# A change to a kernel

A Trainium2 kernel in raw Bass. Each change is traced through the code before it is run; then its result is given, and at the end why.

## The kernel

This version passes the check below. Parts that the changes do not touch are left out, as marked.

~~~python
from contextlib import ExitStack
import concourse.bass as bass
from concourse import mybir
F32 = mybir.dt.float32
F32R = mybir.dt.float32r
BF16 = mybir.dt.bfloat16
I32 = mybir.dt.int32
U32 = mybir.dt.uint32
ALU = mybir.AluOpType
ACT = mybir.ActivationFunctionType
AX = mybir.AxisListType
P = 128
TOPK = 2
LORA_SCALING = 2.0
ROUTED_SCALE = 2.5
def adaln_moe(nc, x, cond, w_base, b_base, lora_a, lora_b, gate_w, w_gate, w_up, w_down,
              sw_gate, sw_up, sw_down, out):
    NB, SEQ, D = x.shape
    E, RANK, _ = lora_a.shape
    F = w_gate.shape[2]
    T = NB * SEQ
    NT = T // P
    K = D // P
    ER = E * RANK
    NS = sw_gate.shape[1] // F
    NE = E + NS
    FULL = F // P
    REST = F - FULL * P
    FC = FULL + 1
    NBLK = (TOPK * T + E * (P - 1)) // P
# ... lines 31 to 41 stand in the diff
    x1_dram = nc.dram_tensor("x1_rows", (T, D), F32, kind="Internal").ap()
    y_dram = nc.dram_tensor("y_slots", (NBLK * P, D), F32, kind="Internal").ap()
    base_dram = nc.dram_tensor("base_rows", (NPRE * P, D), F32, kind="Internal").ap()
    with ExitStack() as ctx:
        def sb(name, shape, dt=F32, where=ctx):
            return where.enter_context(nc.sbuf_tensor(name, shape, dt))
        def sem(name):
# ... lines 49 to 59 stand in the diff
        top_w = [sb(f"top_w{c}", [P, NT]) for c in range(TOPK)]
# ... lines 61 to 66 stand in the diff
            b_h = sb("b_h", [P, DX], F32R, proj)
# ... lines 68 to 74 stand in the diff
            with ExitStack() as raw:
                base_raw = sb("base_raw", [P, K, D], F32, raw)
                a_raw = sb("a_raw", [P, D], F32, raw)
                b_raw = sb("b_raw", [P, K, ER], F32, raw)
                g_raw = sb("g_raw", [E, D], F32, raw)
                gate_t = sb("gate_t", [P, K, E], F32, raw)
# ... lines 81 to 93 stand in the diff
            res = [sb(f"res{i}", [P, D], F32, ffn) for i in range(2)]
            with ExitStack() as route:
                R3 = [P, NT, E]
                with ExitStack() as math:
                    prob = sb("prob", R3, F32, math)
                    prob2 = sb("prob2", R3, F32, math)
# ... lines 100 to 116 stand in the diff
                bbase = sb("bbase", [P, E], F32, route)
                slot_f = sb("slot_f", [P, TOPK, NT], F32, route)
# ... lines 119 to 141 stand in the diff
        s_tx, s_txh, s_txl = sem("s_tx"), sem("s_txh"), sem("s_txl")
        s_main, s_hw, s_thw = sem("s_main"), sem("s_hw"), sem("s_thw")
        s_hwh, s_hwl = sem("s_hwh"), sem("s_hwl")
        s_p, s_x1, s_lg = sem("s_p"), sem("s_x1"), sem("s_lg")
        s_x1st = [sem(f"s_x1st{i}") for i in range(2)]
        s_r, s_exp, s_exp_in, s_gz = sem("s_r"), sem("s_exp"), sem("s_exp_in"), sem("s_gz")
        s_mark, s_rank = sem("s_mark"), sem("s_rank")
        s_hot = sem("s_hot")
        s_perm, s_routed = sem("s_perm"), sem("s_routed")
        def ffn_sems(tag):
            names = "row rt rth rtl G U act g gT gTh gTl D y".split()
            return {n: [sem(f"{tag}_{n}{i}") for i in range(2)] if n == "row" else sem(f"{tag}_{n}")
                    for n in names}
        fp, fe, fs = ffn_sems("pre"), ffn_sems("ex"), ffn_sems("post")
        s_yst = [sem(f"s_yst{i}") for i in range(2)]
        s_idx = sem("s_idx")
        s_bres = [sem(f"s_bres{i}") for i in range(2)]
        s_bout = [sem(f"s_bout{i}") for i in range(2)]
        s_res = [sem(f"s_res{i}") for i in range(2)]
# ... lines 161 to 167 stand in the diff
        def known(i, below):
            return isinstance(i, int) and i < below
# ... lines 170 to 173 left out
        def turns(eng, lo, hi, step, n=2, after=None):
            count = (hi - lo) // n
            if count:
                with eng.Fori(0, count) as j:
                    for u in range(n):
                        step(j * n + (lo + u), (lo + u) % n)
                        if after:
                            after(j, u)
            for i in range(lo + n * count, hi):
# ... lines 183 to 206 stand in the diff
            for c in range(TOPK):
                v.tensor_scalar(row_hot[c][buf][:], iota_row[:], row_of[:, c, bass.ds(t, 1)], None, ALU.is_equal)
# ... lines 209 to 212 left out
        def _(sp):
            sp.dma_start(g_raw[:], gate_w).then_inc(s_cw, 16)
            sp.dma_start(base_raw[:], w_base.rearrange("(k p) c -> p k c", p=P)).then_inc(s_cw, 16)
            sp.dma_start(a_raw[:], lora_a.rearrange("e r c -> (e r) c")).then_inc(s_cw, 16)
# ... lines 217 to 219 left out
            sp.dma_start(bias[:, 0:D], b_base.rearrange("(a o) -> a o", a=1).broadcast_to([P, D])).then_inc(s_cw, 16)
            for k in range(K):
                sp.dma_start(b_col[:, k:k + 1], b_base[k * P:(k + 1) * P].rearrange("(p a) -> p a", a=1)
                             ).then_inc(s_cw, 16)
            for h in range(2):
# ... lines 225 to 272 stand in the diff
                sp.dma_start(rows[par][:], x1_dram[bass.ds(t * P, P), :]).then_inc(s["row"][par], 16)
            def load_res(t, par, done):
                sp.dma_start(res[par][:], x_rows[bass.ds(t * P, P), :]).then_inc(done[par], 16)
# ... lines 276 to 283 stand in the diff
                store_base(t - 2, par)
                load_res(t, par, s_bres)
            turns(sp, 2, NPRE, step_p)
            store_base(NPRE - 2, NPRE % 2)
            store_base(NPRE - 1, (NPRE - 1) % 2)
            def store_y(i, par):
# ... lines 290 to 304 stand in the diff
                load_res(t, t % 2, s_res)
# ... lines 306 to 325 stand in the diff
            def link(ins):
                n_pool[0] += 1
                ins.then_inc(s_pool, 1)
                pool.wait_ge(s_pool, n_pool[0])
            def before_dma():
                pool.tensor_tensor(spare[0:1, 1:2], spare[0:1, 0:1], spare[0:1, 0:1], ALU.add)
            link(pool.memset(spare[:], 0.0))
# ... lines 333 to 349 stand in the diff
            pool.iota(step128[:], pattern=[[P, NT]], base=0, channel_multiplier=0, **small)
            pool.iota(iota_row[:], pattern=[[1, P]], base=0, channel_multiplier=0, **small)
# ... lines 352 to 356 left out
                                    pattern=[[1, P]], channel_multiplier=-1))
            link(pool.memset(upto[:], 1.0))
# ... lines 359 to 364 stand in the diff
                if not known(i, 2):
                    pool.wait_ge(fe["rt"], i - 1)
                pool.tensor_copy(idx[par][:], perm_i[:, bass.ds(i, 1)]).then_inc(s_idx, 1)
# ... lines 368 to 375 left out
            pool.wait_ge(s_yst[0], 16 * ((NBLK + 1) // 2))
            pool.wait_ge(s_yst[1], 16 * (NBLK // 2))
            def gather_y(t, count, to, to_idx, counted, landed):
                for c in range(TOPK):
                    pool.tensor_copy(to_idx[c][:], slot_i[:, c, bass.ds(t, 1)]).then_inc(counted, 1)
                    pool.wait_ge(counted, count + (c + 1))
                    before_dma()
                    pool.indirect_dma_start(to[c][:], None, y_dram,
                                            bass.IndirectOffsetOnAxis(ap=to_idx[c][:, 0:1], axis=0)
                                            ).then_inc(landed, 16)
            def gather_late(t, par):
                if not known(t, NPRE + 2):
# ... lines 388 to 401 stand in the diff
        def pe_turn_g(pe, s, i):
            pe.wait_ge(s["g"], i + 1)
            for c in range(FC):
                mm = pe.transpose(TB[:, c * P:(c + 1) * P], g[:, c * P:(c + 1) * P], ident[:])
            mm.then_inc(s["gT"], 1)
        def pe_gate_up(pe, s, e, rows_ready):
            pe.wait_ge(s["rth"], rows_ready)
            pe.wait_ge(s["rtl"], rows_ready)
            for b, c, name in ((GB, 0, "G"), (UB, F, "U")):
                for k in range(K):
                    wh = gu_h[:, bass.ds(e, 1), k, c:c + F].rearrange("p e f -> p (e f)")
                    wl = gu_l[:, bass.ds(e, 1), k, c:c + F].rearrange("p e f -> p (e f)")
                    mm = three_pass(pe, b[:, 0:F], rt_h[:, k * P:(k + 1) * P], rt_l[:, k * P:(k + 1) * P],
                                    wh, wl, k == 0, k == K - 1)
                mm.then_inc(s[name], 1)
        def pe_turn_rows(pe, s, i, par):
            pe.wait_ge(s["row"][par], half_of(i, par) * 16 + 16)
            for k in range(K):
                mm = pe.transpose(XB[:, k * P:(k + 1) * P], rows[par][:, k * P:(k + 1) * P], ident[:])
            mm.then_inc(s["rt"], 1)
# ... lines 422 to 451 left out
        def dve_rows(v, s, i):
            v.wait_ge(s["rth"], i + 1)
            v.tensor_tensor(rt_l[:], XB[:, 0:D], rt_h[:].bitcast(F32), ALU.subtract).then_inc(s["rtl"], 1)
        def pe_shared(pe, s, u, par, last=False, early=None, late=None):
# ... lines 456 to 474 left out
        def act_shared(sc, s, u, last=False):
            if not known(u, 1):
                act_gt(sc, s, u * 2 - 1)
            act_silu(sc, s, u * 2)
            act_gt(sc, s, u * 2)
            act_silu(sc, s, u * 2 + 1)
            if not last:
                act_rows(sc, s, u + 1)
        @block.tensor
        def _(pe):
# ... lines 485 to 501 left out
            for o in range(K):
                mm = pe.matmul(bank[4][:, 0:E], b_col[:, o:o + 1].broadcast_to([P, P]), gate_t[:, o, :],
# ... lines 504 to 512 stand in the diff
                    pe.wait_ge(s_txh, i + 1)
                    pe.wait_ge(s_txl, i + 1)
                    if not known(i, 4):
                        pe.wait_ge(s_lg, i - 3)
                mm = three_pass(pe, MAIN[par][:, 0:DX + ER], xt_h[par % 2][:, k * P:(k + 1) * P],
                                xt_l[par % 2][:, k * P:(k + 1) * P], wa_h[:, k, :], wa_l[:, k, :],
                                k == 0, k == K - 1)
                if k == K - 1:
                    mm.then_inc(s_main, 1)
            def turn_hw(i):
                pe.wait_ge(s_hw, i + 1)
                pe.transpose(THW[:, 0:P], hw[:], ident[:]).then_inc(s_thw, 1)
# ... lines 525 to 529 left out
            def step(i, par):
                main(i, par, 0)
# ... lines 532 to 538 stand in the diff
            pe.wait_ge(s_cwh, 1)
            pe.wait_ge(s_cwl, 1)
            turn_x(0, 0)
            for i in range(4):
                step(i, i)
# ... lines 544 to 549 stand in the diff
                pe.wait_ge(s_mark, 1)
                W = (NT + 1) * E
                pe.matmul(RANK_B[:, 0:W], tri[:], mark[:].rearrange("p t e -> p (t e)"), start=True, stop=True)
                for t in range(NT):
                    src = mark[:, t:t + 1, :].broadcast_to([P, NT - t, E])
                    mm = pe.matmul(RANK_B[:, (t + 1) * E:W], ones[:], src, start=False, stop=(t == NT - 1),
                                   skip_group_check=True)
                mm.then_inc(s_rank, 1)
            def perm(t, buf):
                pe.wait_ge(s_hot, t + 1)
                for c in range(TOPK):
                    mm = pe.matmul(PERM_B[:, 0:NBLKP], row_hot[c][buf][:], blk_hot[c][buf][:],
                                   start=isinstance(t, int) and t == 0 and c == 0,
                                   stop=isinstance(t, int) and t == NT - 1 and c == TOPK - 1)
                mm.then_inc(s_perm, 1)
            def perm_a(u):
                perm((u - HOT0) * 4, 0)
                perm((u - HOT0) * 4 + 1, 1)
            def perm_b(u):
# ... lines 569 to 585 stand in the diff
            def expert_of(i):
                return pe.value_load(blk_e[0:1, bass.ds(i, 1)], min_val=NS, max_val=NE - 1)
# ... lines 588 to 591 left out
            def e_step(i, par, e_prev, e):
                pe_turn_g(pe, fe, i - 1)
                pe_gate_up(pe, fe, e, i + 1)
                if not (isinstance(i, int) and i == NBLK - 1):
                    pe_turn_rows(pe, fe, i + 1, 1 - par)
                e_down(i - 1, e_prev)
            e0, e1 = expert_of(0), expert_of(1)
            pe.wait_ge(fp["y"], NPRE)
            pe_turn_rows(pe, fe, 0, 0)
# ... lines 601 to 611 stand in the diff
            e_down(NBLK - 1, eb)
            n = NT - NPRE
            pe.wait_ge(fe["y"], NBLK)
# ... lines 615 to 617 left out
            pe_shared(pe, fs, n - 1, (n - 1) % 2, last=True)
# ... lines 619 to 624 stand in the diff
            sc.copy(gate_t[:].rearrange("p k e -> p (k e)"), bank[3][:, 0:K * E]).then_inc(s_gate, 1)
# ... lines 626 to 629 left out
            sc.copy(b_h[:], bank[2][:, 0:DX]).then_inc(s_cwh, 1)
            def a_x(i, par):
                sc.wait_ge(s_tx, i + 1)
                if not known(i, 2):
                    sc.wait_ge(s_main, i - 1)
                sc.copy(xt_h[par % 2][:], TX[:, 0:D]).then_inc(s_txh, 1)
# ... lines 636 to 671 stand in the diff
                sc.wait_ge(s_bout[p], 16 * (NPRE // 2))
            def e_y(i, par):
                sc.wait_ge(fe["D"], i + 1)
                if not known(i, 2):
                    sc.wait_ge(s_yst[par], half_of(i, par) * 16)
                sc.copy(y_sb[par][:], YB[:, 0:D]).then_inc(fe["y"], 1)
            def e_step(i, par):
                act_gt(sc, fe, i - 1)
                act_silu(sc, fe, i)
                if not (isinstance(i, int) and i == NBLK - 1):
                    act_rows(sc, fe, i + 1)
                e_y(i - 1, 1 - par)
# ... lines 684 to 699 left out
        def _(v):
# ... lines 701 to 703 left out
            v.tensor_tensor(b_l[:], bank[2][:, 0:DX], b_h[:].bitcast(F32), ALU.subtract).then_inc(s_cwl, 1)
            def v_x(i, par):
                v.wait_ge(s_txh, i + 1)
                v.tensor_tensor(xt_l[par % 2][:], TX[:, 0:D], xt_h[par % 2][:].bitcast(F32),
                                ALU.subtract).then_inc(s_txl, 1)
            def v_hw(i, par):
                v.wait_ge(s_main, i + 1)
                w = w_tok[:, bass.ds(i, 1), :].rearrange("p t (e r) -> p (t e) r", r=1).broadcast_to([P, E, RANK])
                v.scalar_tensor_tensor(out=hw[:].rearrange("p (e r) -> p e r", e=E),
                                       in0=MAIN[par][:, DX:DX + ER].rearrange("p (e r) -> p e r", e=E),
                                       scalar=LORA_SCALING, in1=w, op0=ALU.mult, op1=ALU.mult).then_inc(s_hw, 1)
            def v_hwl(i):
                v.wait_ge(s_hwh, i + 1)
# ... lines 717 to 725 stand in the diff
                if not known(i, 1):
                    v_hwl(i - 1)
                if not (isinstance(i, int) and i + 1 >= NT):
                    v_x(i + 1, par + 1)
                v_hw(i, par)
                if not known(i, 1):
                    v_x1(i - 1, (par - 1) % 4)
            v_x(0, 0)
            for i in range(4):
                step(i, i)
# ... lines 736 to 741 stand in the diff
                count[0] += 1
                ins.then_inc(s_r, 1)
                v.wait_ge(s_r, count[0])
            def over_e(a):
# ... lines 746 to 751 stand in the diff
                yield "exp"
# ... lines 753 to 797 left out
                yield link(v.tensor_tensor(blk_cmp[:],
                                           iota_blk[0:1, :].rearrange("p (b o) -> p b o", o=1)
                                           .broadcast_to([1, NBLKP, E]),
# ... lines 801 to 808 stand in the diff
                    if next(todo, None) == "exp":
                        break
            def final(s, u, par, counted):
                v.wait_ge(s["D"], u * 2 + 2)
                if not known(u, 2):
                    v.wait_ge(counted[par], half_of(u, par) * 16)
                v.tensor_tensor(y_sb[par][:], YB[:, 0:D], res[par][:], ALU.add).then_inc(s["y"], 1)
            def shared(s, u, par, counted, last=False, mid=None, end=None):
                if not known(u, 1):
                    dve_gt(v, s, u * 2 - 1)
                dve_g(v, s, u * 2)
                if not known(u, 1):
                    final(s, u - 1, 1 - par, counted)
                if mid:
                    mid()
                dve_gt(v, s, u * 2)
                dve_g(v, s, u * 2 + 1)
                if not last:
                    dve_rows(v, s, u + 1)
                if end:
                    end()
            def base_tile(u, par, last=False, mid=None, end=None):
                shared(fp, u, par, s_bout, last, mid, end)
# ... lines 832 to 855 stand in the diff
                dve_g(v, fe, i)
                if not (isinstance(i, int) and i == NBLK - 1):
                    dve_rows(v, fe, i + 1)
# ... lines 859 to 865 left out
            def add_picks(to, picks, t, counted, n):
                for c in range(TOPK):
                    v.scalar_tensor_tensor(out=to[:], in0=picks[c][:], scalar=top_w[c][:, bass.ds(t, 1)],
# ... lines 869 to 894 stand in the diff
def kernel(**inputs):
# ... lines 896 to 909 left out
~~~

## The check

Each version is built for the chip and then run in the instruction-level simulator with its race detector on. The run must end, and the outputs must be finite and agree with the reference within bounds. A version can fail by a data race, a semaphore race, a deadlock, NaN or inf, wrong values, a read of memory that it has not written, or a refusal by the build. The simulator fills memory that was never written with NaN and refuses most reads of bytes that still belong to an earlier tile.

## Change 1, to the kernel above

~~~diff
--- before.py
+++ after.py
@@ -31,11 +31,12 @@
     NBLKP = NBLK + NBLK % 2
     DX = D + E
     HOT0 = 4
-    NPRE = HOT0 + NT // 4
+    HOT1 = HOT0 + NT // 4
+    NPRE = HOT1 + 2
     FIN_A = 3 * NPRE - NT + 2
     RANK_AT = 2
     MATH = 6
-    assert NPRE % 2 == 0 and FIN_A % 2 == 0 and FIN_A >= 2 and NPRE > FIN_A
+    assert HOT1 % 2 == 0 and NPRE % 2 == 0 and FIN_A % 2 == 0 and FIN_A >= 2 and NPRE > FIN_A
     assert SEQ * 2 == P and K == 2 and ER == P and NS == 2 and E == 8 and REST > 0
     x_rows = x.rearrange("b s d -> (b s) d")
     out_rows = out.rearrange("b s d -> (b s) d")
@@ -49,11 +50,12 @@
             return ctx.enter_context(nc.semaphore(name))
         bank = [ctx.enter_context(nc.psum_tensor(f"bank{i}", [P, 512], F32)) for i in range(8)]
         gu_h = sb("gu_h", [P, NE, K, 2 * F], F32R)
+        dn_h = sb("dn_h", [P, NE, FC, D], F32R)
+        with ExitStack() as own:
+            gu_own = sb("gu_own", [P, NE, K, 2 * F], F32, own)
+            dn_own = sb("dn_own", [P, NE, FC, D], F32, own)
         gu_l = sb("gu_l", [P, NE, K, 2 * F], F32R)
-        dn_h = sb("dn_h", [P, NE, FC, D], F32R)
         dn_l = sb("dn_l", [P, NE, FC, D], F32R)
-        gu_raw = sb("gu_raw", [P, K, 2 * F])
-        dn_raw = sb("dn_raw", [P, FC, D])
         ident = sb("ident", [P, P])
         spare = sb("spare", [1, 4])
         logits = sb("logits", [P, NT, E])
@@ -61,6 +63,21 @@
         slot_i = sb("slot_i", [P, TOPK, NT], I32)
         perm_i = sb("perm_i", [P, NBLKP], I32)
         blk_e = sb("blk_e", [1, NBLKP], I32)
+        blk_pack = sb("blk_pack", [1, NBLKP], I32)
+        rows = [sb(f"rows{i}", [P, D]) for i in range(2)]
+        rt_h = sb("rt_h", [P, D], F32R)
+        rt_l = sb("rt_l", [P, D], F32R)
+        act = sb("act", [P, F])
+        g = sb("g", [P, FC * P])
+        down_e = sb("down_e", [P, E])
+        tri = sb("tri", [P, P], BF16)
+        ones = sb("ones", [P, P], BF16)
+        step128 = sb("step128", [P, NT])
+        upto = sb("upto", [P, E, E])
+        iota_row = sb("iota_row", [P, P])
+        iota_blk = sb("iota_blk", [P, NBLKP])
+        tok_id = sb("tok_id", [P, NT])
+        mark = sb("mark", [P, NT + 1, E], BF16)
         with ExitStack() as proj:
             wa_h = sb("wa_h", [P, K, DX + ER], F32R, proj)
             wa_l = sb("wa_l", [P, K, DX + ER], F32R, proj)
@@ -68,7 +85,7 @@
             b_l = sb("b_l", [P, DX], F32R, proj)
             bias = sb("bias", [P, DX], F32, proj)
             w_tok = sb("w_tok", [P, NT, E], F32, proj)
-            xin = [sb(f"xin{i}", [P, D], F32, proj) for i in range(2)]
+            xin = [sb(f"xin{i}", [P, 2, D], F32, proj) for i in range(2)]
             hw = sb("hw", [P, ER], F32, proj)
             hw_h = sb("hw_h", [P, P], F32R, proj)
             hw_l = sb("hw_l", [P, P], F32R, proj)
@@ -81,13 +98,8 @@
                 b_col = sb("b_col", [P, K], F32, raw)
             xt_h = [sb(f"xt_h{i}", [P, D], F32R, proj) for i in range(2)]
             xt_l = [sb(f"xt_l{i}", [P, D], F32R, proj) for i in range(2)]
-            x1 = [sb(f"x1_{i}", [P, D], F32, proj) for i in range(2)]
+            x1 = [sb(f"x1_{i}", [P, 2, D], F32, proj) for i in range(2)]
         with ExitStack() as ffn:
-            rows = [sb(f"rows{i}", [P, D], F32, ffn) for i in range(2)]
-            rt_h = sb("rt_h", [P, D], F32R, ffn)
-            rt_l = sb("rt_l", [P, D], F32R, ffn)
-            act = sb("act", [P, F], F32, ffn)
-            g = sb("g", [P, FC * P], F32, ffn)
             gt_h = sb("gt_h", [P, FC * P], F32R, ffn)
             gt_l = sb("gt_l", [P, FC * P], F32R, ffn)
             y_sb = [sb(f"y_sb{i}", [P, D], F32, ffn) for i in range(2)]
@@ -100,17 +112,11 @@
                     pos = sb("pos", R3, F32, math)
                     tmp = sb("tmp", R3, BF16, math)
                     hot = [sb(f"hot{c}", R3, BF16, math) for c in range(TOPK)]
-                    mark = sb("mark", [P, NT + 1, E], BF16, math)
                     over = sb("over", [P, E, NT], BF16, math)
                 row_hot = [[sb(f"row_hot{c}_{i}", [P, P], F32R, route) for i in range(4)] for c in range(TOPK)]
                 blk_hot = [[sb(f"blk_hot{c}_{i}", [P, NBLKP], F32R, route) for i in range(4)] for c in range(TOPK)]
                 red = sb("red", [P, NT], F32, route)
                 top_v = [sb(f"top_v{c}", [P, NT], F32, route) for c in range(TOPK)]
-                down_e = sb("down_e", [P, E], F32, route)
-                tri = sb("tri", [P, P], BF16, route)
-                ones = sb("ones", [P, P], BF16, route)
-                step128 = sb("step128", [P, NT], F32, route)
-                upto = sb("upto", [P, E, E], F32, route)
                 ee = sb("ee", [P, E, E], F32, route)
                 nb = sb("nb", [P, E], F32, route)
                 bend = sb("bend", [P, E], F32, route)
@@ -119,23 +125,21 @@
                 part_i = sb("part_i", [P, TOPK, NT], I32, route)
                 blk_of = sb("blk_of", [P, TOPK, NT], F32, route)
                 row_of = sb("row_of", [P, TOPK, NT], F32, route)
-                iota_row = sb("iota_row", [P, P], F32, route)
-                iota_blk = sb("iota_blk", [P, NBLKP], F32, route)
-                tok_id = sb("tok_id", [P, NT], F32, route)
                 blk_cmp = sb("blk_cmp", [1, NBLKP, E], BF16, route)
                 blk_ef = sb("blk_ef", [1, NBLKP], F32, route)
+                pack_f = sb("pack_f", [1, NBLKP], F32, route)
             idx = [sb(f"idx{i}", [P, 1], I32, ffn) for i in range(2)]
             pick = [[sb(f"pick{c}_{i}", [P, D], F32, ffn) for i in range(2)] for c in range(TOPK)]
             pidx = [[sb(f"pidx{c}_{i}", [P, 1], I32, ffn) for i in range(2)] for c in range(TOPK)]
-            e_res = sb("e_res", [P, D], F32, ffn)
-            e_pick = [sb(f"e_pick{c}", [P, D], F32, ffn) for c in range(TOPK)]
-            e_pidx = [sb(f"e_pidx{c}", [P, 1], I32, ffn) for c in range(TOPK)]
+            e_res = [sb(f"e_res{i}", [P, D], F32, ffn) for i in range(2)]
+            e_pick = [[sb(f"e_pick{c}_{i}", [P, D], F32, ffn) for i in range(2)] for c in range(TOPK)]
+            e_pidx = [[sb(f"e_pidx{c}_{i}", [P, 1], I32, ffn) for i in range(2)] for c in range(TOPK)]
         s_ident = sem("s_ident")
         s_const = sem("s_const")
         s_cw = sem("s_cw")
         s_cwt, s_gate, s_cwf = sem("s_cwt"), sem("s_gate"), sem("s_cwf")
         s_cwh, s_cwl = sem("s_cwh"), sem("s_cwl")
-        s_raw = [sem(f"s_raw{u}") for u in range(3)]
+        s_raw = [sem(f"s_raw{u}") for u in range(2)]
         s_whi, s_wlo = sem("s_whi"), sem("s_wlo")
         s_pool = sem("s_pool")
         s_xin = [sem(f"s_xin{i}") for i in range(2)]
@@ -161,7 +165,8 @@
         s_pick = [sem(f"s_pick{i}") for i in range(2)]
         s_pidx, s_mix = sem("s_pidx"), sem("s_mix")
         s_out = [sem(f"s_out{i}") for i in range(2)]
-        s_eres, s_epick, s_epidx, s_emix, s_eout = (sem(f"s_e{n}") for n in "res pick pidx mix out".split())
+        s_epidx, s_emix = sem("s_epidx"), sem("s_emix")
+        s_eres, s_epick, s_eout = ([sem(f"s_e{n}{i}") for i in range(2)] for n in "res pick out".split())
         block = ctx.enter_context(nc.Block())
         TX, MAIN, THW = bank[0], bank[1:5], bank[5]
         XB, GB, UB, TB, YB, RANK_B, PERM_B = bank[0], bank[1], bank[2], bank[3], bank[4], bank[6], bank[7]
@@ -183,24 +188,23 @@
                 step(i, i % n)
         def with_early(eng, step):
             def one(m, par):
-                step(m, par, m)
+                step(m, par, m, par)
             one(0, 0)
             one(1, 1)
             turns(eng, 2, FIN_A, one)
-            with eng.Fori(0, NPRE - FIN_A) as j:
-                step(j * 2 + FIN_A, 0, None)
-                step(j * 2 + (FIN_A + 1), 1, j + FIN_A)
+            with eng.Fori(0, (NPRE - FIN_A) // 2) as j:
+                for d in range(2):
+                    step(j * 4 + (FIN_A + 2 * d), 0, j * 2 + (FIN_A + d), d)
+                    step(j * 4 + (FIN_A + 2 * d + 1), 1, None, None)
         def half_of(i, par):
             return i // 2 if isinstance(i, int) else (i - par % 2) // 2
+        def quarter_of(i, par):
+            return i // 4 if isinstance(i, int) else (i - par) // 4
         def weight_parts(e):
             for k in range(K):
-                yield (gu_raw[:, k, :], gu_h[:, bass.ds(e, 1), k, :].rearrange("p e f -> p (e f)"),
-                       gu_l[:, bass.ds(e, 1), k, :].rearrange("p e f -> p (e f)"))
-            yield (dn_raw[:, 0:FULL, :].rearrange("p c d -> p (c d)"),
-                   dn_h[:, bass.ds(e, 1), 0:FULL, :].rearrange("p e c d -> p (e c d)"),
-                   dn_l[:, bass.ds(e, 1), 0:FULL, :].rearrange("p e c d -> p (e c d)"))
-            yield (dn_raw[0:REST, FULL, :], dn_h[0:REST, bass.ds(e, 1), FULL, :].rearrange("p e d -> p (e d)"),
-                   dn_l[0:REST, bass.ds(e, 1), FULL, :].rearrange("p e d -> p (e d)"))
+                yield tuple(w[:, bass.ds(e, 1), k, :].rearrange("p e f -> p (e f)") for w in (gu_own, gu_h, gu_l))
+            yield tuple(w[:, bass.ds(e, 1), 0:FULL, :].rearrange("p e c d -> p (e c d)") for w in (dn_own, dn_h, dn_l))
+            yield tuple(w[0:REST, bass.ds(e, 1), FULL, :].rearrange("p e d -> p (e d)") for w in (dn_own, dn_h, dn_l))
         def hots(v, t, buf):
             if not known(t, 4):
                 v.wait_ge(s_perm, t - 3)
@@ -225,48 +229,22 @@
                 sp.dma_start(w_tok[h * SEQ:(h + 1) * SEQ, :, :],
                              cond.rearrange("(a t h) e -> h a t e", a=1, h=2)[h].broadcast_to([SEQ, NT, E])
                              ).then_inc(s_cw, 16)
-            def load_x(i, par):
-                if not known(i, 2):
-                    sp.wait_ge(s_tx, i - 1)
-                sp.dma_start(xin[par % 2][:], x_rows[bass.ds(i * P, P), :]).then_inc(s_xin[par % 2], 16)
-            def store_x1(i, par):
-                sp.wait_ge(s_x1, i + 1)
-                sp.dma_start(x1_dram[bass.ds(i * P, P), :], x1[par % 2][:]).then_inc(s_x1st[par % 2], 16)
-            def load_unit(n, u):
-                shared = isinstance(n, int) and n < NS
-                e = n - NS
-                if not (isinstance(n, int) and n == 0):
-                    sp.wait_ge(s_wlo, n * 4 - (3 if u == 0 else 2 if u == 1 else 0))
-                if u < K:
-                    for w, sw, c in ((w_gate, sw_gate, 0), (w_up, sw_up, F)):
-                        src = (sw[u * P:(u + 1) * P, n * F:(n + 1) * F] if shared else
-                               w[bass.ds(e, 1), u * P:(u + 1) * P, :].rearrange("e p f -> (e p) f"))
-                        sp.dma_start(gu_raw[:, u, c:c + F], src).then_inc(s_raw[u], 16)
-                else:
-                    src = (sw_down[n * F:(n + 1) * F, :] if shared else
-                           w_down[bass.ds(e, 1)].rearrange("e f d -> (e f) d"))
-                    sp.dma_start(dn_raw[:, 0:FULL, :],
-                                 src[0:FULL * P, :].rearrange("(c p) d -> p c d", p=P)).then_inc(s_raw[2], 16)
-                    sp.dma_start(dn_raw[0:REST, FULL, :], src[FULL * P:F, :]).then_inc(s_raw[2], 16)
+            def load_x(q, buf):
+                if not known(q, 2):
+                    sp.wait_ge(s_tx, q * 2 - 2)
+                sp.dma_start(xin[buf][:], x_rows[bass.ds(q * (2 * P), 2 * P), :].rearrange("(t p) d -> p t d", p=P)
+                             ).then_inc(s_xin[buf], 16)
+            def store_x1(q, buf):
+                sp.wait_ge(s_x1, q * 2 + 2)
+                sp.dma_start(x1_dram[bass.ds(q * (2 * P), 2 * P), :].rearrange("(t p) d -> p t d", p=P),
+                             x1[buf][:]).then_inc(s_x1st[buf], 16)
+            def step_a(q, buf):
+                load_x(q, buf)
+                store_x1(q - 2, buf)
             load_x(0, 0)
             load_x(1, 1)
-            for u in range(3):
-                load_unit(0, u)
-            def step_a(i, par):
-                load_x(i, par)
-                store_x1(i - 2, par)
-            for i in (2, 3):
-                step_a(i, i)
-            for u in range(3):
-                load_unit(1, u)
-            turns(sp, 4, NT, step_a, 4, lambda j, u: load_unit(j + NS, u) if u < 3 else None)
-            for n in range(NS + (NT - 4) // 4, NE):
-                for u in range(3):
-                    load_unit(n, u)
-            store_x1(NT - 2, NT % 2)
-            store_x1(NT - 1, (NT - 1) % 2)
-            for i in range(2):
-                sp.wait_ge(s_x1st[i], 16 * (NT // 2))
+            turns(sp, 2, NT // 2, step_a)
+            store_x1(NT // 2 - 2, 0)
             def load_rows(s, t, par, first):
                 if not known(t, first + 2):
                     sp.wait_ge(s["rt"], t - (first + 1))
@@ -276,8 +254,13 @@
             def store_base(t, par):
                 sp.wait_ge(fp["y"], t + 1)
                 sp.dma_start(base_dram[bass.ds(t * P, P), :], y_sb[par][:]).then_inc(s_bout[par], 16)
+            sp.wait_ge(s_x1st[0], 16)
             for t in range(2):
                 load_rows(fp, t, t, 0)
+            store_x1(NT // 2 - 1, 1)
+            for p in range(2):
+                sp.wait_ge(s_x1st[p], 16 * (NT // 4))
+            for t in range(2):
                 load_res(t, t, s_bres)
             def step_p(t, par):
                 load_rows(fp, t, par, 0)
@@ -290,15 +273,16 @@
                 sp.wait_ge(fe["y"], i + 1)
                 sp.dma_start(y_dram[bass.ds(i * P, P), :], y_sb[par][:]).then_inc(s_yst[par], 16)
             turns(sp, 0, NBLK - 1, store_y)
-            def store_out(t, par):
-                sp.wait_ge(fs["y"], t - (NPRE - 1))
-                sp.dma_start(out_rows[bass.ds(t * P, P), :], y_sb[par][:]).then_inc(s_out[par], 16)
-            def load_base(q):
-                if not known(q, 1):
-                    sp.wait_ge(s_emix, q * 2)
-                    sp.dma_start(out_rows[bass.ds((q - 1) * P, P), :], e_res[:]).then_inc(s_eout, 16)
-                    sp.wait_ge(s_eout, q * 16)
-                sp.dma_start(e_res[:], base_dram[bass.ds(q * P, P), :]).then_inc(s_eres, 16)
+            def store_out(u, par, ready):
+                sp.wait_ge(*ready)
+                sp.dma_start(out_rows[bass.ds((u + NPRE) * P, P), :], y_sb[par][:]).then_inc(s_out[par], 16)
+            def store_early(q, par):
+                sp.wait_ge(s_emix, q * 2 + 2)
+                sp.dma_start(out_rows[bass.ds(q * P, P), :], e_res[par][:]).then_inc(s_eout[par], 16)
+            def load_base(q, par):
+                if not known(q, 2):
+                    sp.wait_ge(s_eout[par], half_of(q, par) * 16)
+                sp.dma_start(e_res[par][:], base_dram[bass.ds(q * P, P), :]).then_inc(s_eres[par], 16)
             sp.wait_ge(fe["rt"], NBLK)
             for t in range(NPRE, NPRE + 2):
                 load_rows(fs, t, t % 2, NPRE)
@@ -306,20 +290,22 @@
             store_y(NBLK - 1, (NBLK - 1) % 2)
             for i in range(2):
                 sp.wait_ge(s_bout[i], 16 * (NPRE // 2))
-            def step_s(m, par, q):
+            def step_s(m, par, q, q_par):
                 load_rows(fs, m + (NPRE + 2), par, NPRE)
+                sp.wait_ge(fs["y"], m + 1)
+                load_res(m + (NPRE + 2), par, s_res)
                 if q is not None:
-                    load_base(q)
-                store_out(m + NPRE, par)
-                load_res(m + (NPRE + 2), par, s_res)
+                    load_base(q, q_par)
+                store_out(m, par, (s_mix, m * 2 + 2))
+                if q is not None:
+                    store_early(q, q_par)
             with_early(sp, step_s)
-            store_out(NT - 2, NT % 2)
-            sp.wait_ge(s_emix, NPRE * 2)
-            sp.dma_start(out_rows[(NPRE - 1) * P:NPRE * P, :], e_res[:]).then_inc(s_eout, 16)
-            store_out(NT - 1, (NT - 1) % 2)
+            n = NT - NPRE
+            store_out(n - 2, n % 2, (s_mix, 2 * n - 2))
+            store_out(n - 1, (n - 1) % 2, (fs["y"], n))
             for i in range(2):
-                sp.wait_ge(s_out[i], 16 * ((NT - NPRE) // 2))
-            sp.wait_ge(s_eout, 16 * NPRE)
+                sp.wait_ge(s_out[i], 16 * (n // 2))
+                sp.wait_ge(s_eout[i], 16 * (NPRE // 2))
         @block.gpsimd
         def _(pool):
             n_pool = [0]
@@ -333,17 +319,6 @@
             link(pool.memset(ident[:], 1.0))
             pool.affine_select(out=ident[:], in_=ident[:], compare_op=ALU.is_equal, fill=0.0, base=0,
                                pattern=[[-1, P]], channel_multiplier=1).then_inc(s_ident, 1)
-            def low_parts(n):
-                for part, (raw_ap, hi, lo) in enumerate(weight_parts(n)):
-                    pool.wait_ge(s_whi, n * 4 + part + 1)
-                    pool.tensor_tensor(lo, raw_ap, hi.bitcast(F32), ALU.subtract).then_inc(s_wlo, 1)
-            for n in range(NS):
-                low_parts(n)
-            with pool.Fori(NS, NE) as n:
-                low_parts(n)
-            pool.wait_ge(s_lg, NT)
-            for p in range(2):
-                pool.wait_ge(s_x1st[p], 16 * (NT // 2))
             small = dict(allow_small_or_imprecise_dtypes=True)
             pool.memset(g[:, F:], 0.0).then_inc(s_gz, 1)
             pool.iota(down_e[:], pattern=[[-1, E]], base=E, channel_multiplier=0, **small)
@@ -359,6 +334,14 @@
             link(pool.affine_select(out=upto[:], in_=upto[:], compare_op=ALU.is_ge, fill=0.0, base=0,
                                     pattern=[[1, E], [-1, E]], channel_multiplier=0))
             pool.memset(mark[:, NT, :], 0.0).then_inc(s_const, 1)
+            def low_parts(n):
+                for part, (own_ap, hi, lo) in enumerate(weight_parts(n)):
+                    pool.wait_ge(s_whi, n * 4 + part + 1)
+                    pool.tensor_tensor(lo, own_ap, hi.bitcast(F32), ALU.subtract).then_inc(s_wlo, 1)
+            for n in range(NS):
+                low_parts(n)
+            with pool.Fori(NS, NE) as n:
+                low_parts(n)
             pool.wait_ge(s_routed, 1)
             pool.wait_ge(fp["rt"], NPRE)
             def gather(i, par):
@@ -388,14 +371,14 @@
                     pool.wait_ge(s_mix, (t - (NPRE + 1)) * 2)
                 gather_y(t, (t - NPRE) * 2, [pick[c][par] for c in range(TOPK)],
                          [pidx[c][par] for c in range(TOPK)], s_pidx, s_pick[par])
-            def gather_early(q):
-                if not known(q, 1):
-                    pool.wait_ge(s_emix, q * 2)
-                gather_y(q, q * 2, e_pick, e_pidx, s_epidx, s_epick)
-            def step_y(m, par, q):
+            def gather_early(q, par):
+                if not known(q, 2):
+                    pool.wait_ge(s_emix, q * 2 - 2)
+                gather_y(q, q * 2, [pick[par] for pick in e_pick], [pi[par] for pi in e_pidx], s_epidx, s_epick[par])
+            def step_y(m, par, q, q_par):
+                if q is not None:
+                    gather_early(q, q_par)
                 gather_late(m + (NPRE + 2), par)
-                if q is not None:
-                    gather_early(q)
             gather_late(NPRE, 0)
             gather_late(NPRE + 1, 1)
             with_early(pool, step_y)
@@ -504,9 +487,9 @@
                                start=(o == 0), stop=(o == K - 1))
             mm.then_inc(s_cwf, 1)
             def turn_x(i, par):
-                pe.wait_ge(s_xin[par % 2], half_of(i, par) * 16 + 16)
+                pe.wait_ge(s_xin[par // 2], quarter_of(i, par) * 16 + 16)
                 for k in range(K):
-                    mm = pe.transpose(TX[:, k * P:(k + 1) * P], xin[par % 2][:, k * P:(k + 1) * P], ident[:])
+                    mm = pe.transpose(TX[:, k * P:(k + 1) * P], xin[par // 2][:, par % 2, k * P:(k + 1) * P], ident[:])
                 mm.then_inc(s_tx, 1)
             def main(i, par, k):
                 if k == 0:
@@ -532,7 +515,7 @@
                 if not known(i, 1):
                     turn_hw(i - 1)
                 if not (isinstance(i, int) and i + 1 >= NT):
-                    turn_x(i + 1, par + 1)
+                    turn_x(i + 1, (par + 1) % 4)
                 main(i, par, 1)
                 if not known(i, 1):
                     lora_out(i - 1, (par - 1) % 4)
@@ -544,6 +527,7 @@
             turns(pe, 4, NT - 1, step, 4)
             step(NT - 1, (NT - 1) % 4)
             turn_hw(NT - 1)
+            pe_turn_rows(pe, fp, 0, 0)
             lora_out(NT - 1, (NT - 1) % 4)
             def rank():
                 pe.wait_ge(s_const, 1)
@@ -569,17 +553,15 @@
                 perm((u - HOT0) * 4 + 2, 2)
                 perm((u - HOT0) * 4 + 3, 3)
             pe.wait_ge(s_wlo, 4 * NS)
-            pe.wait_ge(s_lg, NT)
+            pe.wait_ge(s_lg, NT - 2)
             pe.wait_ge(s_gz, 1)
-            pe_turn_rows(pe, fp, 0, 0)
             for u in range(HOT0):
                 pe_shared(pe, fp, u, u % 2, early=rank if u == RANK_AT else None)
             pe_shared(pe, fp, HOT0, HOT0 % 2, late=lambda: perm_a(HOT0))
-            turns(pe, HOT0 + 1, NPRE - 1, lambda u, par: pe_shared(
+            turns(pe, HOT0 + 1, HOT1, lambda u, par: pe_shared(
                 pe, fp, u, par, early=lambda: perm_b(u - 1), late=lambda: perm_a(u)))
-            pe_shared(pe, fp, NPRE - 1, (NPRE - 1) % 2, last=True, early=lambda: perm_b(NPRE - 2),
-                      late=lambda: perm_a(NPRE - 1))
-            perm_b(NPRE - 1)
+            for u in range(HOT1, NPRE):
+                pe_shared(pe, fp, u, u % 2, last=(u == NPRE - 1), early=(lambda: perm_b(u - 1)) if u == HOT1 else None)
             pe_shared_end(pe, fp, NPRE)
             pe.wait_ge(s_routed, 1)
             pe.wait_ge(s_wlo, 4 * NE)
@@ -601,11 +583,12 @@
             pe_gate_up(pe, fe, e0, 1)
             pe_turn_rows(pe, fe, 1, 1)
             e_step(1, 1, e0, e1)
-            assert (NBLK - 3) % 2 == 0
-            with pe.Fori(0, (NBLK - 3) // 2) as j:
-                ea, eb, ec = (expert_of(j * 2 + (1 + d)) for d in range(3))
-                e_step(j * 2 + 2, 0, ea, eb)
-                e_step(j * 2 + 3, 1, eb, ec)
+            assert (NBLK - 3) % 4 == 0
+            with pe.Fori(0, (NBLK - 3) // 4) as j:
+                word = pe.value_load(blk_pack[0:1, bass.ds(j * 4 + 1, 1)], min_val=0, max_val=E ** 5 - 1)
+                es = [((word >> (3 * d)) & (E - 1)) + NS for d in range(5)]
+                for d in range(4):
+                    e_step(j * 4 + (2 + d), d % 2, es[d], es[d + 1])
             ea, eb = expert_of(NBLK - 2), expert_of(NBLK - 1)
             e_step(NBLK - 1, (NBLK - 1) % 2, ea, eb)
             pe_turn_g(pe, fe, NBLK - 1)
@@ -619,6 +602,23 @@
             pe_shared_end(pe, fs, n)
         @block.scalar
         def _(sc):
+            def load_gu(n):
+                shared = isinstance(n, int) and n < NS
+                for w, sw, c in ((w_gate, sw_gate, 0), (w_up, sw_up, F)):
+                    src = (sw[:, n * F:(n + 1) * F].rearrange("(k p) f -> p k f", p=P) if shared else
+                           w[bass.ds(n - NS, 1)].rearrange("e (k p) f -> p (e k) f", p=P))
+                    sc.dma_start(gu_own[:, bass.ds(n, 1), :, c:c + F].rearrange("p e k f -> p (e k) f"),
+                                 src).then_inc(s_raw[0], 16)
+            def load_dn(n):
+                shared = isinstance(n, int) and n < NS
+                src = (sw_down[n * F:(n + 1) * F, :] if shared else
+                       w_down[bass.ds(n - NS, 1)].rearrange("e f d -> (e f) d"))
+                sc.dma_start(dn_own[:, bass.ds(n, 1), 0:FULL, :].rearrange("p e c d -> p (e c) d"),
+                             src[0:FULL * P, :].rearrange("(c p) d -> p c d", p=P)).then_inc(s_raw[1], 16)
+                sc.dma_start(dn_own[0:REST, bass.ds(n, 1), FULL, :].rearrange("p e d -> p (e d)"),
+                             src[FULL * P:F, :]).then_inc(s_raw[1], 16)
+            load_gu(0)
+            load_dn(0)
             sc.wait_ge(s_ident, 1)
             sc.activation(spare[0:1, 2:3], ident[0:1, 0:1], ACT.Silu)
             sc.wait_ge(s_cwt, 1)
@@ -636,36 +636,52 @@
             def a_hw(i):
                 sc.wait_ge(s_thw, i + 1)
                 sc.copy(hw_h[:], THW[:, 0:P]).then_inc(s_hwh, 1)
-            def high_parts(n, u):
-                sc.wait_ge(s_raw[u], n * 32 + 32)
-                for p, (raw_ap, hi, _) in enumerate(weight_parts(n)):
+            def high_parts(n, u, last=False):
+                if u == 0:
+                    sc.wait_ge(s_raw[0], n * 32 + 32)
+                if u == K:
+                    sc.wait_ge(s_raw[1], n * 32 + 32)
+                for p, (own_ap, hi, _) in enumerate(weight_parts(n)):
                     if p == u or (u == K and p > K):
-                        sc.copy(hi, raw_ap).then_inc(s_whi, 1)
+                        sc.copy(hi, own_ap).then_inc(s_whi, 1)
+                if not last and u == K - 1:
+                    load_gu(n + 1)
+                if not last and u == K:
+                    load_dn(n + 1)
             def step(i, par):
                 if not known(i, 1):
                     a_hw(i - 1)
                 if not (isinstance(i, int) and i + 1 >= NT):
                     a_x(i + 1, par + 1)
             a_x(0, 0)
-            for i in range(4):
-                step(i, i)
-                if i < 3:
-                    high_parts(0, i)
-            for u in range(3):
-                high_parts(1, u)
-            n_turns = (NT - 1 - 4) // 4
-            turns(sc, 4, NT - 1, step, 4, lambda j, u: high_parts(j + 2, u - 1) if u else None)
-            step(NT - 1, (NT - 1) % 4)
+            for n in range(NS):
+                for u in range(4):
+                    step(4 * n + u, u)
+                    if u <= K:
+                        high_parts(n, u)
+            with sc.Fori(NS, NT // 4 - 1) as n:
+                for u in range(4):
+                    step(n * 4 + u, u)
+                    if u <= K:
+                        high_parts(n, u)
+            n_proj = NT // 4
+            for u in range(4):
+                step(NT - 4 + u, u)
+                if u <= K:
+                    high_parts(n_proj - 1, u)
             a_hw(NT - 1)
-            for n in range(NS + n_turns, NE):
-                for u in range(3):
-                    high_parts(n, u)
             act_rows(sc, fp, 0)
+            def high_all(n):
+                for u in range(K + 1):
+                    high_parts(n, u, last=(n == NE - 1))
             act_shared(sc, fp, 0)
+            high_all(n_proj)
             sc.wait_ge(s_exp_in, 1)
             sc.activation(prob[:], pos[:], ACT.Exp).then_inc(s_exp, 1)
-            act_shared(sc, fp, 1)
-            turns(sc, 2, NPRE - 1, lambda u, par: act_shared(sc, fp, u))
+            for u in range(1, NE - n_proj):
+                act_shared(sc, fp, u)
+                high_all(n_proj + u)
+            turns(sc, NE - n_proj, NPRE - 1, lambda u, par: act_shared(sc, fp, u))
             act_shared(sc, fp, NPRE - 1, last=True)
             act_gt(sc, fp, 2 * NPRE - 1)
             for p in range(2):
@@ -717,9 +733,9 @@
                 v.tensor_tensor(hw_l[:], THW[:, 0:P], hw_h[:].bitcast(F32), ALU.subtract).then_inc(s_hwl, 1)
             def v_x1(i, par):
                 v.wait_ge(s_p, i + 1)
-                if not known(i, 2):
-                    v.wait_ge(s_x1st[par % 2], half_of(i, par) * 16)
-                v.tensor_tensor(x1[par % 2][:], MAIN[par][:, 0:D], bias[:, 0:D], ALU.add).then_inc(s_x1, 1)
+                if not known(i, 4) and par % 2 == 0:
+                    v.wait_ge(s_x1st[par // 2], quarter_of(i, par) * 16)
+                v.tensor_tensor(x1[par // 2][:, par % 2, :], MAIN[par][:, 0:D], bias[:, 0:D], ALU.add).then_inc(s_x1, 1)
                 v.tensor_tensor(logits[:, bass.ds(i, 1), :].rearrange("p t e -> p (t e)"), MAIN[par][:, D:DX],
                                 bias[:, D:DX], ALU.add).then_inc(s_lg, 1)
             def step(i, par):
@@ -736,6 +752,7 @@
             turns(v, 4, NT - 1, step, 4)
             step(NT - 1, (NT - 1) % 4)
             v_hwl(NT - 1)
+            dve_rows(v, fp, 0)
             v_x1(NT - 1, (NT - 1) % 4)
             count = [0]
             def link(ins):
@@ -746,6 +763,8 @@
                 return a[:].rearrange("p (t o) -> p t o", o=1).broadcast_to([P, NT, E])
             def routing():
                 v.wait_ge(s_const, 1)
+                for p in range(2):
+                    v.wait_ge(s_x1st[p], 16 * (NT // 4))
                 v.wait_ge(s_lg, NT)
                 yield link(v.tensor_reduce(red[:], logits[:], AX.X, ALU.max))
                 yield v.tensor_tensor(pos[:], logits[:], over_e(red), ALU.subtract).then_inc(s_exp_in, 1)
@@ -801,8 +820,16 @@
                                            bend[0:1, :].rearrange("p (o e) -> p o e", o=1).broadcast_to([1, NBLKP, E]),
                                            ALU.is_ge))
                 yield link(v.tensor_reduce(blk_ef[:], blk_cmp[:], AX.X, ALU.add))
-                yield link(v.tensor_scalar(blk_ef[:], blk_ef[:], float(E - 1), float(NS), ALU.min, ALU.add))
-                yield link(v.tensor_copy(blk_e[:], blk_ef[:]))
+                yield link(v.tensor_scalar(blk_ef[:], blk_ef[:], float(E - 1), None, ALU.min))
+                yield link(v.tensor_scalar(blk_e[:], blk_ef[:], float(NS), None, ALU.add))
+                W = NBLKP - 4
+                yield link(v.tensor_copy(pack_f[:, 0:W], blk_ef[:, 4:NBLKP]))
+                for d in (3, 2, 1, 0):
+                    yield link(v.scalar_tensor_tensor(out=pack_f[:, 0:W], in0=pack_f[:, 0:W], scalar=float(E),
+                                                      in1=blk_ef[:, d:d + W], op0=ALU.mult, op1=ALU.add))
+                yield link(v.tensor_copy(blk_pack[:, 0:W], pack_f[:, 0:W]))
+            def wait_x(u, par):
+                v.wait_ge(s_bres[par], half_of(u, par) * 16 + 16)
             todo = routing()
             def some(n):
                 for _ in range(n):
@@ -832,24 +859,24 @@
             def hot_pair(u, k):
                 for q in range(2):
                     hots(v, (u - HOT0) * 4 + (2 * k + q), 2 * k + q)
-            some(2)
-            v.wait_ge(s_bres[0], 16)
-            v.wait_ge(s_bres[1], 16)
-            dve_rows(v, fp, 0)
             for u in range(HOT0):
-                if u > 1:
-                    v.wait_ge(s_bres[u % 2], (u // 2) * 16 + 16)
+                if u:
+                    wait_x(u - 1, 1 - u % 2)
                 base_tile(u, u % 2, mid=lambda: some(MATH), end=lambda: some(MATH))
             some(100)
-            def hot_tile(u, par, last=False):
-                v.wait_ge(s_bres[par], half_of(u, par) * 16 + 16)
-                base_tile(u, par, last, mid=lambda: hot_pair(u, 0), end=lambda: hot_pair(u, 1))
+            def hot_tile(u, par):
+                wait_x(u - 1, 1 - par)
+                base_tile(u, par, mid=lambda: hot_pair(u, 0), end=lambda: hot_pair(u, 1))
             hot_tile(HOT0, HOT0 % 2)
-            turns(v, HOT0 + 1, NPRE - 1, hot_tile)
-            hot_tile(NPRE - 1, (NPRE - 1) % 2, last=True)
+            turns(v, HOT0 + 1, HOT1, hot_tile)
+            def list_out():
+                v.wait_ge(s_perm, NT)
+                v.tensor_copy(perm_i[:], PERM_B[:, 0:NBLKP]).then_inc(s_routed, 1)
+            for u in range(HOT1, NPRE):
+                wait_x(u - 1, 1 - u % 2)
+                base_tile(u, u % 2, last=(u == NPRE - 1), mid=list_out if u == HOT1 else None)
             dve_gt(v, fp, 2 * NPRE - 1)
-            v.wait_ge(s_perm, NT)
-            v.tensor_copy(perm_i[:], PERM_B[:, 0:NBLKP]).then_inc(s_routed, 1)
+            wait_x(NPRE - 1, (NPRE - 1) % 2)
             final(fp, NPRE - 1, (NPRE - 1) % 2, s_bout)
             def e_step(i, par):
                 dve_gt(v, fe, i - 1)
@@ -869,26 +896,34 @@
                                            in1=to[:], op0=ALU.mult, op1=ALU.add).then_inc(counted, 1)
                     if c == 0:
                         v.wait_ge(counted, n + 1)
-            def mix(u, par):
-                v.wait_ge(s_res[par], half_of(u, par) * 16 + 16)
+            def mix(u, par, to):
                 v.wait_ge(s_pick[par], half_of(u, par) * 32 + 32)
-                add_picks(res[par], [pick[c][par] for c in range(TOPK)], u + NPRE, s_mix, u * 2)
-            def mix_early(q):
-                v.wait_ge(s_eres, q * 16 + 16)
-                v.wait_ge(s_epick, q * 32 + 32)
-                add_picks(e_res, e_pick, q, s_emix, q * 2)
-            def out_tile(u, par, q=None, last=False):
+                add_picks(to, [pick[c][par] for c in range(TOPK)], u + NPRE, s_mix, u * 2)
+            def mix_early(q, par):
+                v.wait_ge(s_eres[par], half_of(q, par) * 16 + 16)
+                v.wait_ge(s_epick[par], half_of(q, par) * 32 + 32)
+                add_picks(e_res[par], [e_pick[c][par] for c in range(TOPK)], q, s_emix, q * 2)
+            def out_tile(m, par, q, q_par):
                 def end():
-                    mix(u, par)
+                    v.wait_ge(fs["y"], m + 1)
+                    mix(m, par, y_sb[par])
                     if q is not None:
-                        mix_early(q)
-                shared(fs, u, par, s_out, last, end=end)
+                        mix_early(q, q_par)
+                v.wait_ge(s_res[par], half_of(m, par) * 16 + 16)
+                shared(fs, m + 1, 1 - par, s_out, end=end)
             dve_rows(v, fs, 0)
-            out_tile(0, 0)
-            with_early(v, lambda m, par, q: out_tile(m + 1, 1 - par, q))
+            shared(fs, 0, 0, s_out)
+            with_early(v, out_tile)
             n = NT - NPRE
-            out_tile(n - 1, (n - 1) % 2, last=True)
+            def end():
+                v.wait_ge(fs["y"], n - 1)
+                mix(n - 2, n % 2, y_sb[n % 2])
+                v.wait_ge(s_res[(n - 1) % 2], (n - 1) // 2 * 16 + 16)
+                mix(n - 1, (n - 1) % 2, res[(n - 1) % 2])
+            v.wait_ge(s_res[n % 2], (n - 2) // 2 * 16 + 16)
+            shared(fs, n - 1, (n - 1) % 2, s_out, last=True, end=end)
             dve_gt(v, fs, 2 * n - 1)
+            v.wait_ge(s_mix, 2 * n)
             final(fs, n - 1, (n - 1) % 2, s_out)
 _INS = ['x', 'cond_8', 'L0_cond_W_base', 'L0_cond_b_base', 'L0_cond_As', 'L0_cond_Bs', 'L0_ffn_gate_w',
         'L0_ffn_w_gate', 'L0_ffn_w_up', 'L0_ffn_w_down', 'L0_ffn_sw_gate', 'L0_ffn_sw_up', 'L0_ffn_sw_down']
~~~

### Trace

1. Hunks in order.
- Constants: `HOT1 = HOT0 + NT // 4`, `NPRE = HOT1 + 2`.
- Weights: `gu_own`/`dn_own` in a closed `own` stack, under `gu_l`/`dn_l`; the raw staging tiles go.
- `rows`, `rt_*`, `act`, `g`, the constants and `mark` leave the overlaid stacks; `blk_pack` and `pack_f` are new.
- `xin`/`x1` hold tile pairs; `e_res`, `e_pick`, `e_pidx` are doubled.
- `s_raw` becomes 2, `s_eres`/`s_epick`/`s_eout` become pairs.
- `with_early`, `quarter_of`, `weight_parts`.
- SP: pair loads and stores, output phase reordered. Pool: constants first, gathers reordered. PE: row turn moved up, `s_lg` wait lowered, packed expert word. ACT: weight loads on its queue.
- DVE: `x1` pairs, routing waits, `out_tile`, `mix` into `y_sb`.

2. Sizes. The assert needs K = 2, E = 8, NS = 2. `NBLK` is 2·NT + 7. The unrolled `high_all(n_proj)` needs NT//4 < 10, and `NPRE > FIN_A` needs NT//4 > 7, so with `HOT1` even NT = 32. Then HOT1 = 12, NPRE = 14, FIN_A = 12, n = 18, NBLK = 71, NBLKP = 72, and (71−3)%4 = 0. F is not printed, so no space total can be formed.

3. Do own and low weights clash? Both pairs have the same shapes and order, so with stack allocation each low byte lies on its own byte. Pool computes `lo = own - hi` in place after `s_whi`, which follows ACT's read. Unit n+1 writes another slot. `load_gu(n + 1)` is issued only after the `s_raw[0]` wait for n*32+32, so one load is in flight per wait. Units 0–7 ride the projection, 8 and 9 use `high_all`, and `last` stops at 9. Closed by those waits.

4. Pairs. Tile i uses buffer (i%4)//2; tile 31 waits `s_xin[1]` at 7*16+16 = 128, the eighth load there. `load_x(q)` waits `s_tx` at 2q−2, which covers both tiles of pair q−2. `v_x1(30, 2)` waits `s_x1st[1]` at 112, stores 1,3,…,13. The odd tile follows on the same DVE queue. No gap.

5. Does the early `pe_turn_rows(pe, fp, 0, 0)` overwrite TX (bank 0)? `main(31)` already waited `s_txh` and `s_txl` at 32. Its rows need `s_x1st[0]` at 16, and pair 0 holds tiles 0 and 1. SP stores pair 15 only after issuing those two loads, and of these SP transfers PE's `lora_out(31)` needs only the row load, so no cycle appears.

6. `s_lg` at NT−2: tiles 28 and 29 sat in banks 1 and 2, which G and U take. Banks 3 and 4 (tiles 30, 31) are written only after `s["g"]`, and `dve_g(0)` stands behind `v_x1(31)` in the DVE queue, which the Trainium skill calls strict FIFO.

7. Overlay of ffn on proj: `res` lies over `wa_l`/`b_h`, and its loads wait for all `x1` stores, hence for the last matmuls. Routing tiles wait `s_x1st` and `s_lg` inside `routing()`. Constants no longer overlap anything, so the removed Pool waits are not needed there. The dropped `some(2)` costs nothing: the old first `mid` met "exp" at once; the new one does red, pos, "exp".

8. Packed word: entry b holds experts b…b+4. W = 68; j = 16 reads entry 65 and covers steps 66–69; 70 is peeled. The largest value, 32767, is exact in fp32.

9. `list_out` in `mid` of tile 12 waits `s_perm` at 32, from `perm_b(11)` passed as `early`. Where `early` falls inside `pe_shared` is in omitted lines; the hot rows it needs were written by tile 11's `end`.

10. Output counts: m runs 0–15, q 0–13 (the `Fori` has one trip: q = 12 at m = 12, q = 13 at m = 14). `s_res[0]` at 144 is nine loads; `s_out` closes at 9·16, `s_eout` at 7·16. `store_early(q)` precedes `load_base(q + 2)` through `s_eout`. `mix(m)` waits `fs["y"]` at m+1, and `store_out` waits `s_mix` at 2m+2. `gather_late(m+16)` waits `s_mix` at 2m+2. These agree.

11. What hands `y_sb` from expert stores to the post phase? `store_y(70)` has par 0: SP waits `fe["y"]` at 71, then a DMA reads `y_sb[0]` and increments `s_yst[0]`. The printed waits on its completion are Pool's, `pool.wait_ge(s_yst[0], 16 * ((NBLK + 1) // 2))`, before any gather from `y_dram`; ACT's `e_y(70)` waits only for 35*16, stores 0–68.

12. Old order: `out_tile(0, 0)` ended with `mix(0)`, waiting `s_pick[0]` at 32. That passed the completion through Pool to DVE before `final(fs, 0)` in the next tile wrote `y_sb[0]`.

13. New order on DVE: `dve_rows(v, fs, 0)`; `shared(fs, 0, 0, s_out)` with no `end`; then `out_tile(0, 0, 0, 0)` waits `s_res[0]` at 16 and calls `shared(fs, 1, …)`, whose `final(fs, 0, 0, s_out)` writes `y_sb[0]`. `known(0, 2)` skips the `s_out` wait. `mix(0)` with its pick wait comes later, in `end`.

14. Could another wait order it? `load_res(14)`, which feeds `s_res[0]`, is issued before `store_y(70)`. Rows 14 and 15 are also loaded before it. `s["D"]` at 2 comes through PE, which waits `fe["y"]` at 71: that ends ACT's write, not the DMA's read. The skill says only the full completion increment shows that a DMA has finished. So nothing printed orders the read of `y_sb[0]` against the DVE write. DVE's seven omitted lines ahead of `add_picks` could hold a `s_yst` wait, but the old order did not need one and the diff adds none. `y_sb[1]` is safe: `final(1)` follows `mix(0)`'s pick wait.

15. Weighing: weights, pairs, packing and counts hold. The `y_sb[0]` write-after-read between `store_y(70)` and `final(fs, 0)` is unordered on every schedule, and is the expected first failure, reported as a data race. Hidden lines with a wait, and the placement of `early`, remain as doubts.

Verdict before the run: it fails with a data race (chance of passing: 25 in 100).

### Result

The version failed with a data race.

~~~text
RaceCondition: Single-core race (core 0)
WRITE(y_sb0) without proper synchronization with prior op READ(y_sb0) that updates s_yst0 to 576, but this WRITE only waited on s_yst0 >= 560. The prior op is SDMA packets on HWDGE queue of SP (qSPDynamicHW) engines 0,1,2,3,4,5,6,7,8,9,10,11,12,13,14,15 (#158 on engine 0).
Prior Instruction I-226 :  SP DMACopy wait:S[ex_y]>=71 out=[dt.float32@y_slots_set+2293760:[[256, 128], [1, 256]]] in=[dt.float32@y_sb0_set:[[256, 128], [1, 256]]] queue=qSPDynamicHW mode=Copy oob_is_err=True cce_op=AluOpType.bypass single_packet=False ant_dge_precooked=True  update:S[s_yst0]+=16
Current Instruction I-4237 : DVE TensorTensor wait:S[post_D]>=2 out=[dt.float32@y_sb0_set:[[256, 128], [1, 256]]] in=[dt.float32@bank4_set:[[512, 128], [1, 256]], dt.float32@res0_set:[[256, 128], [1, 256]]] op=AluOpType.add  update:S[post_y]++1
~~~

## Trying a fix

Steps 11 to 14 found this. The prior op, I-226, is `store_y(70)` reading `y_sb[0]`; it takes `s_yst0` to 576. The writer, I-4237, is `final(fs, 0)`, known past 560 only. DVE needs its own wait, since the change moved `mix(0)` behind that write.

~~~diff
--- before.py
+++ after.py
@@ -914,4 +914,5 @@
             dve_rows(v, fs, 0)
             shared(fs, 0, 0, s_out)
+            v.wait_ge(s_yst[0], 16 * ((NBLK + 1) // 2))
             with_early(v, out_tile)
             n = NT - NPRE
~~~

The wait asks for 16·36 = 576, the full count of stores 0, 2, …, 70, before `final(fs, 0)` writes. `store_y(70)` needs only `fe["y"]` at 71, which precedes the post tiles, so no cycle appears. `y_sb[1]` stays covered: `final(fs, 1)` follows the pick wait of `mix(0)`, and Pool gathers from `y_dram` only after `s_yst[1]` reaches 560. The rest of the reordered output phase is the remaining risk; its printed counts agree. Chance of passing: 84 in 100.

The patched version passed the check.

The run confirms that the wait cures the race; the patched version was not run on a chip. Standing ahead of `out_tile(0, 0, 0, 0)`, the wait also holds `dve_gt` and `dve_g` before `final(fs, 0)`, which the race did not need.

## Why change 1 failed

The deciding rule is on the Trainium skill's DMA page: only the full completion increment shows that a transfer is done. In the kernel before the change, `out_tile(0, 0)` ended in `mix`, whose pick wait stood ahead of `final` and carried Pool's `s_yst` waits to DVE. A chip could store overwritten bytes to `y_dram` (not run).

The trace in hindsight. The forecast was right. Steps 11 to 14 decided it, and they hold. Step 2's bound is false as written: NT = 30 also meets `NPRE > FIN_A`, and NT = 34 meets every term that the step names, though its value NT = 32 is right. Step 7's placing of `res` over `wa_l`/`b_h` rests on F, which is not printed; step 9 rested on the left-out body of `pe_shared`; step 14 left open a hidden `s_yst` wait on DVE. The message settles that last doubt and confirms 71 blocks, hence NT = 32. The patched version, which passed, settles step 9's doubt for the simulator.

To carry over. When a change moves a write ahead of a semaphore wait that also vouched for an earlier DMA store from the same buffer, trace which wait still covers that store's full completion count before the write.
